# A change to a kernel

A Trainium2 kernel in raw Bass. Each change is traced through the code before it is run; then its result is given, and at the end why.

## The inputs

The reference program's inputs, by name, type and shape:

~~~text
x: float32 [64, 64, 128]
ctx_2048: float32 [64, 64, 256]
L0_xattn_w_qkv: float32 [384, 128]
L0_xattn_w_proj: float32 [128, 128]
L0_xattn_b_proj: float32 [128]
L0_ffn_router_w: float32 [8, 128]
L0_ffn_actor_w1: float32 [50, 128]
L0_ffn_actor_b1: float32 [50]
L0_ffn_actor_w2: float32 [6, 50]
L0_ffn_actor_b2: float32 [6]
L0_ffn_gate_w: float32 [8, 336, 128]
L0_ffn_up_w: float32 [8, 336, 128]
L0_ffn_down_w: float32 [8, 128, 336]
L1_xattn_Wq: float32 [128, 1024]
L1_xattn_Wkv: float32 [256, 2048]
L1_xattn_null_kv: float32 [2, 64]
L1_xattn_Wout: float32 [1024, 128]
L1_xattn_ln_scale: float32 [128]
L1_xattn_ln_bias: float32 [128]
L1_ffn_norm_weight: float32 [128]
L1_ffn_router_w: float32 [8, 128]
L1_ffn_sw1: float32 [128, 512]
L1_ffn_sb1: float32 [512]
L1_ffn_sw2: float32 [512, 128]
L1_ffn_sb2: float32 [128]
L1_ffn_ew1: float32 [8, 128, 512]
L1_ffn_eb1: float32 [8, 512]
L1_ffn_ew2: float32 [8, 512, 128]
L1_ffn_eb2: float32 [8, 128]
~~~

## The kernel

This version passes the check below. Parts that the changes do not touch are left out, as marked.

~~~python
from contextlib import ExitStack, contextmanager
from itertools import product
import numpy as np
import concourse.bass as bass
from concourse import mybir
F32 = mybir.dt.float32
F32R = mybir.dt.float32r
ALU = mybir.AluOpType
ACT = mybir.ActivationFunctionType
AX = mybir.AxisListType
P = 128
B, N, C = 64, 64, 128
UNITS = B * N // P
GROUP = 4
GROUPS = UNITS // GROUP
ROUTED = 5
COLS = GROUP * P
# ... lines 18 to 22 left out
BAND = FOUR * D0
# ... lines 24 to 27 left out
REST = HIDDEN0 - WHOLE * P
MIXED_AFTER = (0, 2, 4, 5, 7)
LN_EPS = 1e-5
ROW = C + 2
REGION = B * N
TILE = 512
TILES = 2 * B * N // TILE + E - 1
def chunk_plan():
    plan, mixed = [], []
    for m in range(len(MIXED_AFTER)):
        parts, at = [], m * P
        while at < (m + 1) * P:
            e, first = at // REST, at % REST
            count = min(REST - first, (m + 1) * P - at)
# ... lines 42 to 49 left out
class Earlier:
    def __init__(self):
        self.sems, self.held = [], ExitStack()
    def clear(self, eng, part=0, parts=1):
        for s in self.sems[part::parts]:
            eng.sem_clear(s)
    def replace(self, sems, held):
        self.held.close()
        self.sems, self.held = sems, held
@contextmanager
def stage(nc, earlier):
    with ExitStack() as ctx:
        taken, held = [], ExitStack()
        ctx.sem = lambda name: taken.append(held.enter_context(nc.semaphore(name))) or taken[-1]
# ... lines 64 to 67 left out
class Mark:
    def __init__(self, ctx, nc, name, per=1):
        self.sem, self.per = ctx.sem(name), per
    def credit(self, eng):
        eng.sem_inc(self.sem, 2 * self.per)
    def at(self, u, j=None):
        return u * self.per + (2 * self.per + (self.per if j is None else j))
class At:
    def __init__(self, k, j, lag, width):
        m = j - lag
        self.u, self.half = width * k + m, width // 2 * k + m // 2
        self.slot, self.slot4 = m % 2, m % 4
def pipeline(units, depth, step, width=2):
    for t in range(units + depth):
        step(lambda lag, t=t: At(t // width, t % width, lag, width), lambda lag, t=t: 0 <= t - lag < units)
def finish_stats(nc, ctx, tag, stats, mean, rstd, rms):
    var = ctx.enter_context(nc.sbuf_tensor(f"{tag}_var", [P, UNITS], F32))
    tmp = ctx.enter_context(nc.sbuf_tensor(f"{tag}_tmp", [P, 2, UNITS], F32))
    root = ctx.enter_context(nc.sbuf_tensor(f"{tag}_root", [P, UNITS], F32))
    chain = ctx.sem(f"{tag}_stat_steps")
    rooted = ctx.sem(f"{tag}_rooted")
    asked = ctx.sem(f"{tag}_root_asked")
    ready = ctx.sem(f"{tag}_stats_ready")
    def vector(dve):
        n = [0]
        def link(ins):
            n[0] += 1
            ins.then_inc(chain, 1)
            dve.wait_ge(chain, n[0])
        even_mean, even_m2 = stats[:, :, 1], stats[:, :, 2]
        odd_mean, odd_m2 = stats[:, :, 4], stats[:, :, 5]
        link(dve.tensor_tensor(mean[:, :], even_mean, odd_mean, ALU.add))
        link(dve.tensor_scalar(mean[:, :], mean[:, :], 0.5, None, ALU.mult))
        link(dve.tensor_tensor(tmp[:, 0, :], even_mean, odd_mean, ALU.subtract))
        link(dve.tensor_tensor(tmp[:, 0, :], tmp[:, 0, :], tmp[:, 0, :], ALU.mult))
        link(dve.tensor_tensor(tmp[:, 1, :], even_m2, odd_m2, ALU.add))
        link(dve.tensor_scalar(tmp[:, 1, :], tmp[:, 1, :], 1.0 / C, None, ALU.mult))
        link(dve.scalar_tensor_tensor(out=var[:, :], in0=tmp[:, 0, :], scalar=0.25, in1=tmp[:, 1, :],
                                      op0=ALU.mult, op1=ALU.add))
        if rms:
            link(dve.tensor_scalar(tmp[:, 0, :], var[:, :], LN_EPS, 1e-8, ALU.add, ALU.mult))
            dve.tensor_tensor(tmp[:, 0, :], tmp[:, 0, :], var[:, :], ALU.add).then_inc(asked, 1)
        else:
            dve.tensor_scalar(tmp[:, 0, :], var[:, :], LN_EPS, None, ALU.add).then_inc(asked, 1)
        dve.wait_ge(rooted, 1)
        dve.reciprocal(rstd[:, :], root[:, :]).then_inc(ready, 1)
    def scalar(act):
# ... lines 115 to 120 stand in the diff
    def __init__(self, nc, ctx, a):
        def split(name, shape):
            return [ctx.enter_context(nc.sbuf_tensor(f"b_{name}_{n}", shape, F32R)) for n in ("hi", "lo")]
        self.w_hi, self.w_lo = split("w", [P, 2, CHUNKS, P])
        self.wd_hi, self.wd_lo = split("wd", [P, CHUNKS, C])
        self.aw_hi, self.aw_lo = split("aw", [P, P])
        self.rw = ctx.enter_context(nc.sbuf_tensor("b_rw", [P, 2, E], F32R))
        flat = lambda t: t.rearrange("p s c -> p (s c)")
        wide = CHUNKS * P
        jobs = []
        for m in range(2):
            jobs += pieces(flat(self.w_hi[:, m, :, :]), flat(self.w_lo[:, m, :, :]), a["b_w"][m], wide // 3)
        jobs += pieces(flat(self.wd_hi[:, :, :]), flat(self.wd_lo[:, :, :]), a["b_wd"], wide // 3)
        jobs += pieces(self.rw[:, 0, :], self.rw[:, 1, :], a["b_rw"]) + pieces(self.aw_hi[:, :], self.aw_lo[:, :], a["b_aw1T"])
# ... lines 135 to 141 stand in the diff
        def ps(name, shape):
            return ctx.enter_context(nc.psum_tensor("a_" + name, shape, F32))
        def sem(name):
            return ctx.sem("a_" + name)
# ... lines 146 to 150 left out
        mean = sb("mean", [P, UNITS])
        rstd = sb("rstd", [P, UNITS])
        xn = sb("xn", [P, 2, C])
# ... lines 154 to 167 left out
        raw_w = sb("raw_w", [P, coming.SLOTS, coming.widest])
# ... lines 169 to 174 left out
        raw_ps = out_ps[:, 0, :, :]
        o_ps = out_ps[:, 1, :, :].rearrange("p g (t c) -> p (g t) c", t=4)
        loaded, first_stats, zeroed, y_begun = sem("loaded"), sem("first_stats"), sem("zeroed"), sem("y_begun")
# ... lines 178 to 183 stand in the diff
        v_in = [sem(f"v_in{s}") for s in range(2)]
        xn_done, biased = mark("xn_done"), mark("biased")
        xnT_ps_done, xnT_done = mark("xnT_ps_done"), mark("xnT_done")
# ... lines 187 to 193 left out
        vec_stats, act_stats, stats_ready = finish_stats(nc, ctx, "a", stats, mean, rstd, False)
        def head_values(t, r=slice(0, P)):
# ... lines 196 to 198 left out
        def raw_of(i):
            src = coming.jobs[i][2]
            return raw_w[0:src.shape[0], i % coming.SLOTS, 0:src.shape[1]]
        block = ctx.block()
        @block.sync
        def _(sp):
# ... lines 205 to 209 left out
            for dst, src in ((wqkv[:, :, :], w_qkvT), (wproj[:, :, :], w_projT), (bias_bc[:, :], b_proj),
                             (ident[:, :], consts["ident"]), (headmask[:, :], consts["headmask"])):
                sp.dma_start(dst, src).then_inc(loaded, 16)
            def step(at, on):
                if on(0):
                    a = at(0)
                    sp.wait_ge(scores_done.sem, scores_done.at(a.u - 2))
                    sp.dma_start(kT[:, a.slot, :, :].rearrange("p b k -> p (b k)")[:, N:3 * N],
                                 ctx_kT[:, bass.ds(a.u * P, P)]).then_inc(k_in[a.slot], 16)
                    sp.wait_ge(cv_done.sem, cv_done.at(a.u - 2))
                    sp.dma_start(cv[:, a.slot, :], ctx_v[:, bass.ds(a.u * P, P)]).then_inc(v_in[a.slot], 16)
# ... lines 221 to 223 left out
                    if not odd and 0 <= i < len(coming.jobs):
                        if i >= coming.SLOTS:
                            sp.wait_ge(w_lo_made, i - coming.SLOTS + 1)
                        sp.dma_start(raw_of(i), coming.jobs[i][2]).then_inc(w_landed[i % coming.SLOTS], 16)
            sp.wait_ge(blanked, 1)
            pipeline(UNITS, DEPTH, step, 4)
            sp.dma_start(rows[E * REGION:, :].rearrange("(p r) f -> p (r f)", p=P), blank[:, :]).then_inc(filled, 16)
            sp.wait_ge(filled, 16 * (UNITS + 1))
        @block.gpsimd
        def _(pool):
# ... lines 234 to 238 left out
            pool.wait_ge(loaded, 5 * 16)
            pool.wait_ge(zeroed, 1)
            def split(u):
                i, low = divmod(u - AFTER, 2)
                if 0 <= i < len(coming.jobs):
                    hi, lo, src = coming.jobs[i]
                    if low:
                        pool.wait_ge(w_hi_made, i + 1)
                        pool.tensor_tensor(lo, raw_of(i), hi.bitcast(F32), ALU.subtract).then_inc(w_lo_made, 1)
                    else:
                        pool.wait_ge(w_landed[i % coming.SLOTS], 16 * (i // coming.SLOTS + 1))
                        pool.tensor_tensor(hi, raw_of(i), zero[0:src.shape[0], 0:1].to_broadcast(list(src.shape)), ALU.subtract
                                           ).then_inc(w_hi_made, 1)
            def step(at, on):
# ... lines 253 to 259 left out
                pool.sem_inc(values_begun, 1)
# ... lines 261 to 264 left out
                pool.wait_ge(xn_done.sem, xn_done.at(u))
# ... lines 266 to 278 left out
        def _(act):
# ... lines 280 to 295 left out
            def queries(a):
                act.wait_ge(qkv_done.sem, qkv_done.at(a.u))
                act.wait_ge(qx_done.sem, qx_done.at(a.u - 2))
                act.activation(qT[:, a.slot, :], in_ps[:, 1, :], ACT.Copy,
                               scale=float(D0) ** -0.5).then_inc(qkv_out.sem, 1)
# ... lines 301 to 313 left out
            def step(at, on):
# ... lines 315 to 329 left out
                if on(0):
                    own_values(at(0))
# ... lines 332 to 343 stand in the diff
                      y_done):
                m.credit(pe)
            pe.wait_ge(loaded, 5 * 16)
            def scores(a):
# ... lines 348 to 351 left out
                for b, t, i in product(range(2), range(2), range(FOUR)):
                    rows = slice(i * BAND, (i + 1) * BAND)
                    m = pe.matmul(score_ps[:, i, b, t, :], qx[rows, a.slot, b, 2 * t:2 * t + 2, :].rearrange("p h q -> p (h q)"),
                                  kT[rows, a.slot, b, :], start=True, stop=True)
# ... lines 356 to 377 left out
            def turn_x(a, old):
                pe.wait_ge(xn_done.sem, xn_done.at(a.u))
                if old:
                    pe.wait_ge(resid_done.sem, resid_done.at(old.u))
                pe.transpose(in_ps[:, 0, :], xn[:, a.slot, :], ident[:, :]).then_inc(xnT_ps_done.sem, 1)
            def turn_outputs(a, new):
# ... lines 384 to 387 left out
                pe.transpose(y_ps, o[:, :, :, :].rearrange("p b r d -> p (b r d)"), ident[:, :]).then_inc(oT_ps_done.sem, 1)
# ... lines 389 to 396 left out
            def project_out(a, new):
# ... lines 398 to 400 left out
                pe.sem_inc(y_begun, 1)
# ... lines 402 to 431 left out
        def _(dve):
            for m in (xn_done, max_done, sub_done, recip_done, o_done, resid_done):
                m.credit(dve)
            for s in range(4):
                dve.wait_ge(x_loaded[s], 16)
                for u in range(s * UNITS // 4, (s + 1) * UNITS // 4):
                    m = dve.bn_stats(stats[:, u, :], x[:, u, :])
            m.then_inc(first_stats, 1)
            dve.wait_ge(first_stats, 1)
            vec_stats(dve)
            dve.wait_ge(stats_ready, 1)
            def shift(a, b):
# ... lines 444 to 447 left out
                dve.wait_ge(max_done.sem, max_done.at(a.u, b + 1))
                dve.wait_ge(probT_ps_done.sem, probT_ps_done.at(a.u - 1, b + 1))
# ... lines 450 to 455 stand in the diff
                    dve.wait_ge(oT_ps_done.sem, oT_ps_done.at(a.u - 1))
                dve.reciprocal(recip[:, b, :], o_ps[:, :, D0]).then_inc(recip_done.sem, 1)
# ... lines 458 to 461 left out
            def step(at, on):
                if on(0):
                    a = at(0)
                    dve.wait_ge(xnT_ps_done.sem, xnT_ps_done.at(a.u - 2))
                    dve.tensor_scalar(xn[:, a.slot, :], x[:, bass.ds(a.u, 1), :].rearrange("p a f -> p (a f)"),
                                      mean[:, bass.ds(a.u, 1)], rstd[:, bass.ds(a.u, 1)],
                                      ALU.subtract, ALU.mult).then_inc(xn_done.sem, 1)
                if on(1):
                    shift(at(1), 0)
                if on(2):
                    normalise(at(2), 0)
                if on(1):
# ... lines 474 to 479 stand in the diff
                    dve.wait_ge(y_done.sem, y_done.at(a.u))
                    dve.wait_ge(biased.sem, biased.at(a.u))
# ... lines 482 to 488 stand in the diff
    def __init__(self, ctx, name):
        self.sem = ctx.sem(name)
    def credit(self, eng):
        eng.sem_inc(self.sem, self.AHEAD)
    def at(self, n):
        return self.AHEAD + n
class Routing:
    def __init__(self, nc, ctx):
        def sb(name, shape, dt=F32):
            return ctx.enter_context(nc.sbuf_tensor("route_" + name, shape, dt))
        self.sums = sb("sums", [P, 2, P], F32R)
        self.before = sb("before", [P, E, E])
        self.first_row = sb("first_row", [P, E])
        self.ids = sb("ids", [P, 2, UNITS])
        self.in_group = sb("in_group", [P, E])
        self.seen = sb("seen", [P, E], F32R)
        self.dest = sb("dest", [P, 2, GROUP], mybir.dt.int32)
        self.pay = sb("pay", [P, 2, GROUP, ROW])
class SplitWeights:
    def __init__(self, nc, ctx, tag, jobs, nth, raw=None, slots=3):
        self.jobs, self.slots, self.nth = jobs, slots, nth
        widest = max(src.shape[1] for _, _, src in jobs)
        self.raw = (ctx.enter_context(nc.sbuf_tensor(f"{tag}_raw", [P, self.slots, widest], F32)) if raw is None
                    else raw[:, 0:self.slots * widest].rearrange("p (s n) -> p s n", n=widest))
        self.landed = [ctx.sem(f"{tag}_w_landed{s}") for s in range(self.slots)]
        self.hi_made = ctx.sem(f"{tag}_w_hi")
        self.pool_split, self.dve_split = ctx.sem(f"{tag}_w_pool"), ctx.sem(f"{tag}_w_dve")
    def source(self, i):
        rows, n = self.jobs[i][2].shape
# ... lines 518 to 528 left out
    def scalar(self, act, first, last):
        for i in range(first, last):
            act.wait_ge(self.landed[i % self.slots], 16 * (i // self.slots + 1))
            act.activation(self.jobs[i][0], self.source(i), ACT.Copy).then_inc(self.hi_made, 1)
    def rest(self, eng, first, last, is_pool):
        for i in range(first, last):
            if (i % self.nth == self.nth - 1) == is_pool:
                hi, lo, _ = self.jobs[i]
                eng.wait_ge(self.hi_made, i + 1)
                eng.tensor_tensor(lo, self.source(i), hi.bitcast(F32), ALU.subtract
                                  ).then_inc(self.pool_split if is_pool else self.dve_split, 1)
    def share(self, s, steps):
        n = len(self.jobs)
        return n * s // steps, n * (s + 1) // steps
def pieces(hi, lo, src, most=1024):
# ... lines 544 to 550 stand in the diff
    MATS = 2
    ZG, ZU = 3, 2
    LAG = 4
# ... lines 554 to 557 left out
    TOTAL = GROUPS * S
# ... lines 559 to 573 left out
    with stage(nc, earlier) as ctx:
        def sb(name, shape, dt=F32):
            return ctx.enter_context(nc.sbuf_tensor(tag + name, shape, dt))
        def ps(name, shape):
            return ctx.enter_context(nc.psum_tensor(tag + name, shape, F32))
        def sem(name):
            return ctx.sem(tag + name)
        def tally(name):
# ... lines 582 to 589 stand in the diff
        h_hi, h_lo = (sb(f"h_{n}", [P, HS, COLS], F32R) for n in ("hi", "lo"))
        gw, gm = sb("gw", [P, WS, COLS]), sb("gm", [P, len(mixed_tiles), COLS])
        yT = sb("yT", [P, 2, COLS])
# ... lines 593 to 600 left out
        aw_hi, aw_lo = held.aw_hi, held.aw_lo
# ... lines 602 to 606 left out
        small = ((ab1[:, :], a["b_ab1"]), (aw2[:, :], a["b_aw2T"]), (ab2[:, :], a["b_ab2"]),
                 (kcode[:, :], a["kcode"]), (before[:, :, :], a["before"]))
        zg_ps, zu_ps = ps("zg", [P, ZG, COLS]), ps("zu", [P, ZU, COLS])
# ... lines 610 to 616 stand in the diff
        exp_done, scored, scT_ps_done, scT_done = (tally(n) for n in ("exp", "scored", "scT_ps", "scT"))
        r_step = sem("r_step")
        gate_done, up_done, sg_done, weighed = (tally(n) for n in ("gate", "up", "sg", "weighed"))
        h_done, hi_done, lo_done, down_done = (tally(n) for n in ("h", "hi", "lo", "down"))
        copied, fin_ps_done, resid_done = tally("copied"), tally("fin_ps"), tally("resid")
        stored = sem("stored")
        c_landed = [sem(f"c_landed{s}") for s in range(2)]
# ... lines 624 to 630 stand in the diff
            g, rest = divmod(n - offset, S)
            return g if rest == 0 and 0 <= g < GROUPS else None
        def unit_tiles(g):
# ... lines 634 to 640 left out
        def _(sp):
            for dst, src in small:
                sp.dma_start(dst, src).then_inc(loaded, 16)
            def from_dram(dst, g, e):
                return sp.dma_start(dst, gates[g:g + 1, e, :].to_broadcast([dst.shape[0], COLS]))
            for g in range(GROUPS):
                sp.wait_ge(scT_done.sem, scT_done.at(g + 1))
                sp.dma_start(gates[g, :, :], scT[:, g % 2, :]).then_inc(stored, 16)
                sp.wait_ge(stored, 16 * (g + 1))
                for i in range(len(gate_tiles)):
# ... lines 651 to 658 left out
                    else:
# ... lines 660 to 663 left out
                        for e, _, count in PLAN[s]:
                            from_dram(gm[row:row + count, n, :], g, e).then_inc(gm_in[n], 16)
                            row += count
                for i in range(2 * g, 2 * g + 2):
                    if i < len(coming.jobs):
                        if i >= 2:
                            sp.wait_ge(c_lo_made, 2 * (i - 1))
                        sp.dma_start(coming.raw[:, i % 2, :], coming.jobs[i][2]).then_inc(c_landed[i % 2], 16)
# ... lines 672 to 674 left out
        def _(pool):
# ... lines 676 to 678 left out
            def split(n):
# ... lines 680 to 682 left out
                if 0 <= piece < len(coming.jobs) and rest < 20 and not odd and q < 4:
# ... lines 684 to 686 left out
                    src = coming.raw[:, piece % 2, cols]
                    if low:
                        pool.wait_ge(c_hi_made, 2 * piece + half + 1)
                        pool.tensor_tensor(lo[:, cols], src, hi[:, cols].bitcast(F32), ALU.subtract).then_inc(c_lo_made, 1)
                    else:
                        pool.wait_ge(c_landed[piece % 2], 16 * (piece // 2 + 1))
                        pool.tensor_tensor(hi[:, cols], src, zero[:, 0:1].to_broadcast([P, coming.PIECE]), ALU.subtract
                                           ).then_inc(c_hi_made, 1)
            for n in ticks:
                split(n)
                m = n - 1
                if 0 <= m < TOTAL:
                    pool.wait_ge(hi_done.sem, hi_done.at(m + 1))
                    pool.wait_ge(down_done.sem, down_done.at(m + 1 - HS))
                    pool.tensor_tensor(h_lo[:, m % HS, :], h[:, m % HF, :], h_hi[:, m % HS, :].bitcast(F32), ALU.subtract
                                       ).then_inc(lo_done.sem, 1)
        @block.scalar
# ... lines 704 to 710 stand in the diff
                    act.wait_ge(down_done.sem, down_done.at((g + 1) * S))
                    act.wait_ge(fin_ps_done.sem, fin_ps_done.at(g - 1))
# ... lines 713 to 717 left out
                if 0 <= m < TOTAL:
                    act.wait_ge(h_done.sem, h_done.at(m + 1))
# ... lines 720 to 727 stand in the diff
                        last = act.activation(xn[:, i, :], x[:, u, :], ACT.Identity, scale=rstd[:, u:u + 1],
                                              bias=shift[:, u:u + 1])
                    last.then_inc(xn_done.sem, 1)
                g = due(n, hook["xT"])
                if g is not None:
# ... lines 733 to 736 left out
                if g is not None:
                    act.wait_ge(soft_done.sem, soft_done.at(g + 1))
                    act.activation(probs[:, :, :], probs[:, :, :], ACT.Exp).then_inc(exp_done.sem, 1)
                    act.wait_ge(loaded, 16 * len(small))
                    act.wait_ge(hidden_done.sem, hidden_done.at(g + 1))
                    act.wait_ge(logits_done.sem, logits_done.at(g))
                    act.activation(ah[:, :], t_ps[0:AH, :], ACT.Gelu_apprx_tanh, bias=ab1[:, 0:1]).then_inc(gelu_done.sem, 1)
                g = due(n, hook["scT"])
                if g is not None:
# ... lines 746 to 751 stand in the diff
                      fin_ps_done):
                m.credit(pe)
# ... lines 754 to 774 left out
            for n in ticks:
                g = due(n, hook["xT"])
                if g is not None:
                    pe.wait_ge(xn_done.sem, xn_done.at(g + 1))
# ... lines 779 to 797 left out
                if g is not None:
                    pe.wait_ge(copied.sem, copied.at(g + 1))
                    pe.wait_ge(gelu_done.sem, gelu_done.at(min(g + 3, GROUPS)))
                    pe.wait_ge(scT_done.sem, scT_done.at(min(g + 2, GROUPS)))
# ... lines 802 to 806 left out
                if g is not None:
                    pe.wait_ge(loaded, 16 * len(small))
# ... lines 809 to 815 left out
                if g is not None:
# ... lines 817 to 819 left out
                    for i in range(GROUP):
                        m = pe.transpose(t_ps[0:E, i * P:(i + 1) * P], score[:, i, :], ident[:, :])
# ... lines 822 to 825 left out
                    down(n - LAG)
        @block.vector
# ... lines 828 to 837 stand in the diff
                ins.then_inc(r_step, 1)
                dve.wait_ge(r_step, count[0])
# ... lines 840 to 842 left out
            first = before[:, :, :].unsqueeze(1).to_broadcast([P, GROUP, E, E])
            wide_k = lambda t: t.unsqueeze(2).to_broadcast([P, GROUP, KMAX])
            over = lambda t: t.unsqueeze(1).to_broadcast([P, GROUP, KMAX])
            def softmax(g):
# ... lines 847 to 853 left out
                dve.tensor_tensor(probs[:, :, :], probs[:, :, :], wide(red[:, :]), ALU.subtract).then_inc(soft_done.sem, 1)
            def ranks(g, n):
# ... lines 856 to 860 left out
                if n == 1:
                    if g == 0:
                        dve.wait_ge(loaded, 16 * len(small))
# ... lines 864 to 904 left out
            for n in ticks:
# ... lines 906 to 909 left out
                if g is not None:
                    dve.wait_ge(xhi_done.sem, xhi_done.at(g + 1))
                    dve.wait_ge(up_done.sem, up_done.at((g - 1) * S if g else 0))
                    dve.tensor_tensor(x_lo[:, g % 2, :], t_ps[:, :], x_hi[:, g % 2, :].bitcast(F32),
                                      ALU.subtract).then_inc(xlo_done.sem, 1)
                g = due(n, hook["soft"])
                if g is not None:
                    softmax(g)
                g = due(n, FINISH)
                if g is not None:
# ... lines 920 to 922 left out
                for k, offset in enumerate(hook["ranks"]):
                    g = due(n, offset)
                    if g is not None:
                        ranks(g, k)
                for k, offset in enumerate(hook["choose"]):
# ... lines 928 to 968 stand in the diff
        def split(name, shape):
            return [ctx.enter_context(nc.sbuf_tensor(f"c_{name}_{n}", shape, F32R)) for n in ("hi", "lo")]
        self.wq_hi, self.wq_lo = split("wq", [P, PAIRS, P])
        self.wk_hi, self.wk_lo = split("wk", [P, 2, PAIRS, P])
        self.wv_hi, self.wv_lo = split("wv", [P, 2, H * D1])
        flat = lambda t: t.rearrange("p r c -> p (r c)")
        self.jobs = pieces(flat(self.wq_hi[:, :, :]), flat(self.wq_lo[:, :, :]), a["c_wq"], 2 * self.PIECE)
        for cc in range(2):
            self.jobs += pieces(flat(self.wk_hi[:, cc, :, :]), flat(self.wk_lo[:, cc, :, :]), a["c_wk"][cc], 2 * self.PIECE)
        for cc in range(2):
            self.jobs += pieces(self.wv_hi[:, cc, :], self.wv_lo[:, cc, :], a["c_wv"][cc], 2 * self.PIECE)
        self.raw = raw[:, 0:4 * self.PIECE].rearrange("p (s n) -> p s n", s=2)
def attention1(nc, earlier, x, stats, ident, a, route, dest_rows, held, norms):
    with stage(nc, earlier) as ctx:
        def sb(name, shape, dt=F32):
            return ctx.enter_context(nc.sbuf_tensor("c_" + name, shape, dt))
        def ps(name, shape):
            return ctx.enter_context(nc.psum_tensor("c_" + name, shape, F32))
        def sem(name):
            return ctx.sem("c_" + name)
        def tally(name):
            return Tally(ctx, "c_" + name)
        def split(name, shape):
# ... lines 992 to 1003 left out
        mean, rstd, shift = sb("mean", [P, UNITS]), sb("rstd", [P, UNITS]), sb("shift", [P, UNITS])
        xn = sb("xn", [P, 4, C])
# ... lines 1006 to 1044 left out
        loaded, zeroed, shifted, negated = sem("loaded"), sem("zeroed"), sem("shifted"), sem("negated")
# ... lines 1046 to 1060 left out
        vec_stats, act_stats, stats_ready = finish_stats(nc, ctx, "c_s", stats, mean, rstd, False)
# ... lines 1062 to 1095 left out
        def _(sp):
# ... lines 1097 to 1101 left out
            for dst, src in small:
                sp.dma_start(dst, src).then_inc(loaded, 16)
# ... lines 1104 to 1113 left out
        def _(pool):
# ... lines 1115 to 1118 left out
            def split_context(w):
                if is_unit(w):
# ... lines 1121 to 1124 left out
                    pool.tensor_tensor(c_hi[:, p % 2, :, cols], craw[:, p % 2, :, cols],
                                       zero[:, 0:1].unsqueeze(2).to_broadcast([P, CC, P]), ALU.subtract).then_inc(hi_c.sem, 1)
                    pool.wait_ge(hi_c.sem, hi_c.at(w + 1))
                    pool.tensor_tensor(c_lo[:, p % 2, :, cols], craw[:, p % 2, :, cols],
                                       c_hi[:, p % 2, :, cols].bitcast(F32), ALU.subtract).then_inc(lo_c.sem, 1)
            def scale(w, i):
# ... lines 1131 to 1136 left out
            def scale_y(w):
                if is_unit(w) and w % GROUP == GROUP - 1 and w < UNITS - 1:
# ... lines 1139 to 1141 left out
                    pool.wait_ge(loaded, 16 * len(small))
# ... lines 1143 to 1151 left out
            def compare(g):
# ... lines 1153 to 1156 left out
                pool.tensor_tensor(ge[:, :, :, :], by_j, by_e, ALU.subtract).then_inc(compared.sem, 1)
# ... lines 1158 to 1164 left out
            def route_on_pool(n):
                if n == 0:
# ... lines 1167 to 1169 left out
                    pool.tensor_tensor(route.sums[:, :, :].rearrange("p n f -> p (n f)"), sums_raw,
                                       zero[:, 0:1].to_broadcast([P, 2 * P]), ALU.subtract).then_inc(rw_made, 1)
# ... lines 1172 to 1194 left out
        def _(act):
# ... lines 1196 to 1199 left out
            def normalise(w):
                if is_unit(w):
                    act.wait_ge(shifted, 1)
                    act.wait_ge(turned_x.sem, turned_x.at(w - 3))
                    act.activation(xn[:, w % 4, :], x[:, w, :], ACT.Identity, scale=rstd[:, w:w + 1],
                                   bias=shift[:, w:w + 1]).then_inc(normed.sem, 1)
# ... lines 1206 to 1211 left out
            def queries_out(u, i):
                if is_qk(u):
# ... lines 1214 to 1216 left out
                    act.activation(qx[:, p % 2, r:r + 2, :].rearrange("p r t -> p (r t)"), p_ps[:, i, :], ACT.Copy,
                                   scale=float(D1) ** -0.5).then_inc(q_out.sem, 1)
            def keys_out(u, i):
                if is_qk(u):
# ... lines 1221 to 1224 left out
                    act.activation(kx[:, p % 2, r:r + 2, :].rearrange("p r t -> p (r t)"), p_ps[:, i, :], ACT.Identity,
                                   bias=less_nk[:, 0:1]).then_inc(k_out.sem, 1)
            def null_prob(w):
                if is_unit(w):
                    act.wait_ge(clipped.sem, clipped.at(w + 1))
                    act.wait_ge(added.sem, added.at(w - 1))
                    act.activation(p0[:, w % 2, :, :], top[:, w % 2, :, :], ACT.Exp, scale=-1.0).then_inc(p0_done.sem, 1)
# ... lines 1232 to 1248 left out
            def out_turned(w):
# ... lines 1250 to 1252 left out
                if is_unit(w) and w % 2 == 0:
# ... lines 1254 to 1256 left out
                    act.activation(yT[:, :], yT_ps, ACT.Identity, bias=y_null[:, 0:1]).then_inc(y_out.sem, 1)
            def roots(w):
                if is_unit(w) and w % GROUP == GROUP - 1:
                    g = w // GROUP
                    act.wait_ge(var_done.sem, var_done.at(g + 1))
                    act.activation(y_root[:, :], y_var[:, :], ACT.Sqrt).then_inc(root_done.sem, 1)
                    if 1 <= g <= ROUTED:
                        act.wait_ge(r_var_done.sem, r_var_done.at(g))
                        act.wait_ge(r_scaled.sem, r_scaled.at(g - 1))
                        act.activation(r_root[:, :], r_var[:, :], ACT.Sqrt).then_inc(r_root_done.sem, 1)
# ... lines 1267 to 1270 left out
            def fill(g):
# ... lines 1272 to 1274 left out
                for u in range(GROUP):
                    for i in range(2):
                        m = act.activation(pay[:, i, u, 2:], x[:, g * GROUP + u, :], ACT.Identity, scale=r_rstd[:, g % 2, u:u + 1],
                                           bias=r_shift[:, g % 2, u:u + 1])
# ... lines 1279 to 1305 left out
        def _(pe):
# ... lines 1307 to 1352 left out
            def scores(w):
                if is_unit(w):
# ... lines 1355 to 1358 left out
                    for r in range(PAIRS):
                        for b in range(2):
                            for par in range(2):
                                rows, at = head_rows[par], w % 2 * P + b * N
# ... lines 1363 to 1444 left out
        def _(dve):
# ... lines 1446 to 1477 left out
            def subtract(w):
# ... lines 1479 to 1506 left out
            count = [0]
            def link(ins):
                count[0] += 1
                ins.then_inc(y_step, 1)
                dve.wait_ge(y_step, count[0])
# ... lines 1512 to 1561 left out
            chain = [0]
# ... lines 1563 to 1597 left out
            def choose(g):
                ahead = ge[:, :, :, :].rearrange("p u e j -> p u (e j)")
                beats = gt[:, :, :, :].rearrange("p u e j -> p u (e j)")
                first = route.before[:, :, :].rearrange("p e j -> p (e j)").unsqueeze(1).to_broadcast([P, GROUP, E * E])
# ... lines 1602 to 1685 left out
def sorted_experts(nc, earlier, x, stats, ident, a, rows, planes, out, route, norms):
    tag = "d_"
    CH = 4
# ... lines 1689 to 1697 left out
    PAY, XN = 3, 3
    W = 2 * CH * P
    with stage(nc, earlier) as ctx:
        def sb(name, shape, dt=F32):
            return ctx.enter_context(nc.sbuf_tensor(tag + name, shape, dt))
        def ps(name, shape):
            return ctx.enter_context(nc.psum_tensor(tag + name, shape, F32))
        def sem(name):
            return ctx.sem(tag + name)
# ... lines 1707 to 1714 left out
        sums, before, first_row, ids, in_group, seen = (route.sums, route.before, route.first_row, route.ids, route.in_group,
                                                        route.seen)
# ... lines 1717 to 1719 left out
        mean, rstd = norms.mean, norms.rstd
        xn = sb("xn", [P, XN, GROUP, C])
# ... lines 1722 to 1763 left out
        loaded, norm_in = sem("loaded"), sem("norm_in")
        xn_done, xT_done, xhi_done, xlo_done = (tally(n) for n in ("xn", "xT", "xhi", "xlo"))
# ... lines 1766 to 1786 left out
        last_part = slice(norms.FIRST_PART, UNITS)
# ... lines 1788 to 1818 left out
        def bias(k, c):
# ... lines 1820 to 1940 left out
        def _(act):
# ... lines 1942 to 1957 left out
            def hidden(s):
                k, c = divmod(s, CH)
                if s < CH * JOBS and not on_dve(k, c):
                    act.wait_ge(z_done.sem, z_done.at(s + 1))
                    act.wait_ge(lo_done.sem, lo_done.at(s + 1 - HF))
                    act.activation(h[:, s % HF, :], z_ps[:, s % ZS, :], ACT.Relu,
                                   bias=bias(k, c)).then_inc(h_act.sem, 1)
# ... lines 1965 to 1996 left out
            def step(k, c):
                weights.scalar(act, *share(k, c))
                if c == 0:
# ... lines 2000 to 2002 left out
                    act.activation(y_sb[:, j % 2, :], y_ps[:, j % 2, :], ACT.Identity,
                                   bias=bias(j, CH)).then_inc(y_done.sem, 1)
# ... lines 2005 to 2010 left out
        def _(pe):
# ... lines 2012 to 2066 left out
            def turn_shared(i):
                pe.wait_ge(xn_done.sem, xn_done.at(i + 1))
                pe.wait_ge(xlo_done.sem, xlo_done.at(job_of(i)))
                turn(t_ps, lambda u: xn[:, i % XN, u, :]).then_inc(xT_done.sem, 1)
# ... lines 2071 to 2119 left out
        def _(dve):
# ... lines 2121 to 2124 left out
            def link(ins, chain):
                steps[chain] += 1
                ins.then_inc(chain, 1)
                dve.wait_ge(chain, steps[chain])
            def normalise(g):
# ... lines 2130 to 2136 left out
                m.then_inc(xn_done.sem, 1)
# ... lines 2138 to 2149 left out
            def choose(g, c):
# ... lines 2151 to 2153 left out
                first = before[:, :, :].unsqueeze(1).to_broadcast([P, GROUP, E, E])
# ... lines 2155 to 2212 left out
            def low(s):
# ... lines 2214 to 2220 left out
                if 0 <= q < CH * JOBS:
                    dve.wait_ge(hi_done.sem, hi_done.at(q + 1))
                    dve.wait_ge(down_done.sem, down_done.at(q + 1 - HS))
                    dve.tensor_tensor(h_lo[:, q % HS, :], h[:, q % HF, :], h_hi[:, q % HS, :].bitcast(F32),
                                      ALU.subtract).then_inc(lo_done.sem, 1)
            def drain():
# ... lines 2227 to 2232 left out
                dve.wait_ge(loaded, 16 * len(small))
# ... lines 2234 to 2311 left out
            for i in range(BY_POOL + len(SUMS_AT), GROUPS):
                join(i)
def program(nc, a, rows, gates, planes, out):
    with ExitStack() as ctx:
        earlier = Earlier()
        x = ctx.enter_context(nc.sbuf_tensor("x_resid", [P, UNITS, C], F32))
        stats = ctx.enter_context(nc.sbuf_tensor("x_stats", [P, UNITS, 6], F32))
        ident = ctx.enter_context(nc.sbuf_tensor("identity", [P, P], F32))
        headmask = ctx.enter_context(nc.sbuf_tensor("headmask", [P, FOUR], F32))
        route = Routing(nc, ctx)
        norms = Norms(nc, ctx)
        with ExitStack() as last_two:
# ... lines 2324 to 2332 stand in the diff
            @block.sync
            def _(sp):
                earlier.clear(sp, 0, 5)
            @block.scalar
            def _(act):
                earlier.clear(act, 1, 5)
            @block.vector
            def _(dve):
                earlier.clear(dve, 2, 5)
            @block.gpsimd
            def _(pool):
                earlier.clear(pool, 3, 5)
            @block.tensor
            def _(pe):
                earlier.clear(pe, 4, 5)
        earlier.replace([], ExitStack())
# ... lines 2349 to 2405 left out
def kernel(**inputs):
# ... lines 2407 to 2412 left out
    rows = nc.dram_tensor("rows_dram", (E * REGION + TILE, ROW), F32, kind="Internal").ap()
    gates = nc.dram_tensor("gates_dram", (GROUPS, E, COLS), F32, kind="Internal").ap()
# ... lines 2415 to 2419 left out
~~~

## The check

Each version is built for the chip and then run in the instruction-level simulator with its race detector on. The run must end, and the outputs must be finite and agree with the reference within bounds. A version can fail by a data race, a semaphore race, a deadlock, NaN or inf, wrong values, a read of memory that it has not written, or a refusal by the build. The simulator fills memory that was never written with NaN and refuses most reads of bytes that still belong to an earlier tile.

## Change 1, to the kernel above

~~~diff
--- before.py
+++ after.py
@@ -115,6 +115,56 @@
         act.wait_ge(asked, 1)
         act.activation(root[:, :], tmp[:, 0, :], ACT.Sqrt).then_inc(rooted, 1)
     return vector, scalar, ready
+class Norms:
+    FIRST_PART = UNITS - GROUP
+    def __init__(self, nc, ctx, name="norms_", rms=True):
+        def sb(part, shape):
+            return ctx.enter_context(nc.sbuf_tensor(name + part, shape, F32))
+        self.rms = rms
+        self.mean, self.rstd, self.var, self.root = (sb(n, [P, UNITS]) for n in ("mean", "rstd", "var", "root"))
+        if not rms:
+            self.shift, self.xn = sb("shift", [P, UNITS]), sb("xn", [P, GROUP, C])
+        self.tmp = sb("tmp", [P, 2, UNITS])
+    def vector(self, dve, stats, part, chain, count, asked, rooted, ready, split=False):
+        def link(ins):
+            count[0] += 1
+            ins.then_inc(chain, 1)
+            dve.wait_ge(chain, count[0])
+        mean, var = self.mean[:, part], self.var[:, part]
+        first, second = self.tmp[:, 0, part], self.tmp[:, 1, part]
+        even_mean, even_m2 = stats[:, part, 1], stats[:, part, 2]
+        odd_mean, odd_m2 = stats[:, part, 4], stats[:, part, 5]
+        link(dve.tensor_tensor(mean, even_mean, odd_mean, ALU.add))
+        link(dve.tensor_scalar(mean, mean, 0.5, None, ALU.mult))
+        link(dve.tensor_tensor(first, even_mean, odd_mean, ALU.subtract))
+        link(dve.tensor_tensor(first, first, first, ALU.mult))
+        link(dve.tensor_tensor(second, even_m2, odd_m2, ALU.add))
+        link(dve.tensor_scalar(second, second, 1.0 / C, None, ALU.mult))
+        link(dve.scalar_tensor_tensor(out=var, in0=first, scalar=0.25, in1=second, op0=ALU.mult, op1=ALU.add))
+        if self.rms:
+            link(dve.tensor_scalar(first, var, LN_EPS, 1e-8, ALU.add, ALU.mult))
+            dve.tensor_tensor(first, first, var, ALU.add).then_inc(asked, 1)
+        else:
+            dve.tensor_scalar(first, var, LN_EPS, None, ALU.add).then_inc(asked, 1)
+        if split:
+            return
+        self.vector_end(dve, part, chain, count, rooted, ready)
+    def vector_end(self, dve, part, chain, count, rooted, ready):
+        def link(ins):
+            count[0] += 1
+            ins.then_inc(chain, 1)
+            dve.wait_ge(chain, count[0])
+        mean, rstd, root = (t[:, part] for t in (self.mean, self.rstd, self.root))
+        dve.wait_ge(rooted, 1)
+        if self.rms:
+            dve.reciprocal(rstd, root).then_inc(ready, 1)
+        else:
+            link(dve.reciprocal(rstd, root))
+            dve.scalar_tensor_tensor(out=self.shift[:, part], in0=mean, scalar=-1.0, in1=rstd, op0=ALU.mult, op1=ALU.mult
+                                     ).then_inc(ready, 1)
+    def scalar(self, act, part, asked, rooted):
+        act.wait_ge(asked, 1)
+        act.activation(self.root[:, part], self.tmp[:, 0, part], ACT.Sqrt).then_inc(rooted, 1)
 class ExpertWeights:
     PIECE = CHUNKS * P * 3 // 8
     SLOTS = 4
@@ -135,7 +185,7 @@
         self.jobs = jobs
         self.widest = wide // 3
 def attention0(nc, earlier, x, stats, ident, headmask, x_in, w_qkvT, w_projT, b_proj, ctx_kT, ctx_v, consts,
-               rows, coming):
+               rows, coming, lead):
     with stage(nc, earlier) as ctx:
         def sb(name, shape, dt=F32):
             return ctx.enter_context(nc.sbuf_tensor("a_" + name, shape, dt))
@@ -178,6 +228,9 @@
         values_begun = sem("values_begun")
         w_landed = [sem(f"w_landed{s}") for s in range(coming.SLOTS)]
         w_hi_made, w_lo_made = sem("w_hi_made"), sem("w_lo_made")
+        stats_taken = sem("stats_taken")
+        lead_steps, lead_asked, lead_rooted, lead_ready = (sem(n) for n in ("lead_steps", "lead_asked", "lead_rooted",
+                                                                             "lead_ready"))
         blanked, filled = sem("blanked"), sem("filled")
         x_loaded = [sem(f"x_loaded{s}") for s in range(4)]
         k_in = [sem(f"k_in{s}") for s in range(2)]
@@ -332,12 +385,18 @@
                     queries(at(0))
                 if on(2):
                     copy_raw(at(2), 1)
+                    if at(2).u == UNITS - 1:
+                        lead.scalar(act, slice(0, lead.FIRST_PART), lead_asked, lead_rooted)
                 if on(0):
                     own_keys(at(0))
                 if on(1):
                     exps(at(1), 1)
                     copy_probs(at(1), 0)
             pipeline(UNITS, DEPTH, step, 4)
+            act.wait_ge(lead_ready, 1)
+            for i in range(GROUP):
+                act.activation(lead.xn[:, i, :], x[:, i, :], ACT.Identity, scale=lead.rstd[:, i:i + 1],
+                               bias=lead.shift[:, i:i + 1])
         @block.tensor
         def _(pe):
             for m in (xnT_ps_done, qkv_done, scores_done, probT_ps_done, pv_done, turned, oT_ps_done,
@@ -450,6 +509,7 @@
                 dve.tensor_tensor(prob[:, b, :, :].rearrange("p (i t) k -> p i t k", t=2), score_ps[:, :, b, :, :],
                                   by_band(top[:, b, :]).unsqueeze(3).to_broadcast([P, FOUR, 2, KEYS0]),
                                   ALU.subtract).then_inc(sub_done.sem, 1)
+            lead_count = [0]
             def normalise(a, b):
                 dve.wait_ge(turned.sem, turned.at(a.u, b + 1))
                 if b == 0:
@@ -474,6 +534,12 @@
                     shift(at(1), 1)
                 if on(2):
                     normalise(at(2), 1)
+                    if at(2).u == UNITS - 2:
+                        dve.wait_ge(stats_taken, UNITS - GROUP)
+                        lead.vector(dve, stats, slice(0, lead.FIRST_PART), lead_steps, lead_count, lead_asked, lead_rooted,
+                                    lead_ready, True)
+                    if at(2).u == UNITS - 1:
+                        lead.vector_end(dve, slice(0, lead.FIRST_PART), lead_steps, lead_count, lead_rooted, lead_ready)
                 if on(3):
                     a = at(3)
                     xu = x[:, bass.ds(a.u, 1), :].rearrange("p a f -> p (a f)")
@@ -482,7 +548,7 @@
                     dve.tensor_tensor(xu, y_ps, xu, ALU.add).then_inc(resid_done.sem, 1)
                     dve.wait_ge(resid_done.sem, resid_done.at(a.u))
                     dve.bn_stats(stats[:, bass.ds(a.u, 1), :].rearrange("p a s -> p (a s)"),
-                                 x[:, bass.ds(a.u, 1), :].rearrange("p a f -> p (a f)"))
+                                 x[:, bass.ds(a.u, 1), :].rearrange("p a f -> p (a f)")).then_inc(stats_taken, 1)
             pipeline(UNITS, DEPTH, step, 4)
 class Tally:
     AHEAD = 8
@@ -544,7 +610,7 @@
     n = src.shape[1]
     return [(hi[:, i:min(i + most, n)], lo[:, i:min(i + most, n)], src[:, i:min(i + most, n)])
             for i in range(0, n, most)]
-def experts(nc, earlier, x, stats, ident, a, gates, held, coming):
+def experts(nc, earlier, x, stats, ident, a, gates, held, coming, lead):
     tag = "b_"
     S = CHUNKS
     PLAN = chunk_plan()
@@ -582,8 +648,7 @@
             return Tally(ctx, tag + name)
         w_hi, w_lo, wd_hi, wd_lo, rw = held.w_hi, held.w_lo, held.wd_hi, held.wd_lo, held.rw
         before = sb("before", [P, E, E])
-        mean, rstd, shift = sb("mean", [P, UNITS]), sb("rstd", [P, UNITS]), sb("shift", [P, UNITS])
-        xn = sb("xn", [P, GROUP, C])
+        rstd, shift, xn = lead.rstd, lead.shift, lead.xn
         x_hi, x_lo = (sb(f"x_{n}", [P, 2, COLS], F32R) for n in ("hi", "lo"))
         uw = sb("uw", [P, 2, COLS])
         h = sb("h", [P, HF, COLS])
@@ -610,7 +675,7 @@
         y_ps = ps("y", [P, COLS])
         t_ps, l_ps = ps("t", [P, COLS]), ps("l", [P, COLS])
         logit_ps = l_ps[:, 0:GROUP * 2 * E].rearrange("p (u n e) -> p u n e", n=2, e=E)
-        loaded, shifted = sem("loaded"), sem("shifted")
+        loaded = sem("loaded")
         xn_done, xT_ps_done, xhi_done, xlo_done = (tally(n) for n in ("xn", "xT_ps", "xhi", "xlo"))
         router_done, summed, max_done, soft_done = (tally(n) for n in ("router", "summed", "max", "soft"))
         hidden_done, gelu_done, logits_done, al_done = (tally(n) for n in ("hidden", "gelu", "logits", "al"))
@@ -624,7 +689,9 @@
         c_hi_made, c_lo_made = sem("c_hi_made"), sem("c_lo_made")
         gw_in = [sem(f"gw_in{i}") for i in range(WS)]
         gm_in = [sem(f"gm_in{i}") for i in range(len(mixed_tiles))]
-        vec_stats, act_stats, stats_ready = finish_stats(nc, ctx, tag + "s", stats, mean, rstd, False)
+        lead_steps, lead_asked, lead_rooted, lead_ready = (sem(n) for n in ("lead_steps", "lead_asked", "lead_rooted",
+                                                                             "lead_ready"))
+        last_part = slice(lead.FIRST_PART, UNITS)
         block = ctx.block()
         ticks = range(-START, TOTAL + FINISH - S + 5)
         def due(n, offset):
@@ -704,7 +771,6 @@
         def _(act):
             for m in (xn_done, xhi_done, gelu_done, exp_done, scT_done, sg_done, hi_done, copied):
                 m.credit(act)
-            act_stats(act)
             for n in ticks:
                 g = due(n, READ)
                 if g is not None:
@@ -720,8 +786,11 @@
                     act.wait_ge(down_done.sem, down_done.at(m + 1 - HS))
                     act.activation(h_hi[:, m % HS, :], h[:, m % HF, :], ACT.Copy).then_inc(hi_done.sem, 1)
                 g = due(n, hook["norm"])
-                if g is not None:
-                    act.wait_ge(shifted, 1)
+                if g == 0:
+                    act.sem_inc(xn_done.sem, 1)
+                elif g is not None:
+                    if g == GROUPS - 1:
+                        act.wait_ge(lead_ready, 1)
                     act.wait_ge(xT_ps_done.sem, xT_ps_done.at(g))
                     for i in range(GROUP):
                         u = g * GROUP + i
@@ -746,6 +815,8 @@
                     act.wait_ge(scT_ps_done.sem, scT_ps_done.at(g + 1))
                     act.wait_ge(weighed.sem, weighed.at((g - 1) * S if g else 0))
                     act.activation(scT[:, g % 2, :], t_ps[0:E, :], ACT.Copy).then_inc(scT_done.sem, 1)
+                    if g == 0:
+                        lead.scalar(act, last_part, lead_asked, lead_rooted)
         @block.tensor
         def _(pe):
             for m in (xT_ps_done, router_done, hidden_done, logits_done, scT_ps_done, gate_done, up_done, down_done,
@@ -828,10 +899,6 @@
         def _(dve):
             for m in (xlo_done, summed, soft_done, max_done, al_done, scored, h_done, weighed, resid_done):
                 m.credit(dve)
-            vec_stats(dve)
-            dve.wait_ge(stats_ready, 1)
-            dve.scalar_tensor_tensor(out=shift[:, :], in0=mean[:, :], scalar=-1.0, in1=rstd[:, :], op0=ALU.mult,
-                                     op1=ALU.mult).then_inc(shifted, 1)
             count = [0]
             def link(ins):
                 count[0] += 1
@@ -928,41 +995,13 @@
                     g = due(n, offset)
                     if g is not None:
                         choose(g, k)
+                        if g == 0 and k == 2:
+                            lead.vector(dve, stats, last_part, lead_steps, [0], lead_asked, lead_rooted, lead_ready)
                 g = due(n, FINISH + 4)
                 if g is not None:
                     dve.wait_ge(resid_done.sem, resid_done.at(g + 1))
                     for i in range(GROUP):
                         dve.bn_stats(stats[:, g * GROUP + i, :], x[:, g * GROUP + i, :])
-class Norms:
-    FIRST_PART = UNITS - GROUP
-    def __init__(self, nc, ctx):
-        def sb(name, shape):
-            return ctx.enter_context(nc.sbuf_tensor("norms_" + name, shape, F32))
-        self.mean, self.rstd, self.var, self.root = (sb(n, [P, UNITS]) for n in ("mean", "rstd", "var", "root"))
-        self.tmp = sb("tmp", [P, 2, UNITS])
-    def vector(self, dve, stats, part, chain, count, asked, rooted, ready):
-        def link(ins):
-            count[0] += 1
-            ins.then_inc(chain, 1)
-            dve.wait_ge(chain, count[0])
-        mean, rstd, var, root = (t[:, part] for t in (self.mean, self.rstd, self.var, self.root))
-        first, second = self.tmp[:, 0, part], self.tmp[:, 1, part]
-        even_mean, even_m2 = stats[:, part, 1], stats[:, part, 2]
-        odd_mean, odd_m2 = stats[:, part, 4], stats[:, part, 5]
-        link(dve.tensor_tensor(mean, even_mean, odd_mean, ALU.add))
-        link(dve.tensor_scalar(mean, mean, 0.5, None, ALU.mult))
-        link(dve.tensor_tensor(first, even_mean, odd_mean, ALU.subtract))
-        link(dve.tensor_tensor(first, first, first, ALU.mult))
-        link(dve.tensor_tensor(second, even_m2, odd_m2, ALU.add))
-        link(dve.tensor_scalar(second, second, 1.0 / C, None, ALU.mult))
-        link(dve.scalar_tensor_tensor(out=var, in0=first, scalar=0.25, in1=second, op0=ALU.mult, op1=ALU.add))
-        link(dve.tensor_scalar(first, var, LN_EPS, 1e-8, ALU.add, ALU.mult))
-        dve.tensor_tensor(first, first, var, ALU.add).then_inc(asked, 1)
-        dve.wait_ge(rooted, 1)
-        dve.reciprocal(rstd, root).then_inc(ready, 1)
-    def scalar(self, act, part, asked, rooted):
-        act.wait_ge(asked, 1)
-        act.activation(self.root[:, part], self.tmp[:, 0, part], ACT.Sqrt).then_inc(rooted, 1)
 class ProjectionWeights:
     PIECE = 256
     def __init__(self, nc, ctx, a, raw):
@@ -2324,9 +2363,10 @@
             projections = ProjectionWeights(nc, last_two, a, route.pay[:, :, :, :].rearrange("p n u f -> p (n u f)"))
             with ExitStack() as first_two:
                 units = ExpertWeights(nc, first_two, a)
+                lead = Norms(nc, first_two, "lead_", False)
                 attention0(nc, earlier, x, stats, ident, headmask, a["x"], a["a_wqkvT"], a["a_wprojT"], a["a_bproj"],
-                           a["a_ctx_kT"], a["a_ctx_v"], a, rows, units)
-                experts(nc, earlier, x, stats, ident, a, gates, units, projections)
+                           a["a_ctx_kT"], a["a_ctx_v"], a, rows, units, lead)
+                experts(nc, earlier, x, stats, ident, a, gates, units, projections, lead)
             attention1(nc, earlier, x, stats, ident, a, route, rows, projections, norms)
         sorted_experts(nc, earlier, x, stats, ident, a, rows, planes, out, route, norms)
         with nc.Block() as block:
~~~

### Trace

1. Hunks in order.
- `Norms` moves up and gains `name`, `rms`, `shift`, `xn`, `split` and `vector_end`.
- `attention0` takes `lead`, and five semaphores are added: `stats_taken`, `lead_steps`, `lead_asked`, `lead_rooted`, `lead_ready`.
- Its ACT stream gains `lead.scalar` at lag 2 and, after the pipeline, four activations into `lead.xn`.
- Its DVE stream gains `lead.vector` (unit 30), `lead.vector_end` (unit 31) and an increment on `bn_stats`.
- `experts` takes `rstd, shift, xn` from `lead` and drops `shifted`, `finish_stats`, `act_stats` and `vec_stats`.
- Its ACT norm for g=0 becomes a bare `sem_inc`, g=7 waits for `lead_ready`, and `lead.scalar` follows `scT` of g=0. Its DVE calls `lead.vector` after `choose(0, 2)`.
- `program` builds `lead` in `first_two`.

2. Constants: UNITS = 64*64/128 = 32, GROUP = 4, GROUPS = 8, FIRST_PART = 28. Hence `slice(0, 28)` is done in `attention0` and `last_part` = 28..31 in `experts`. With width 4, `At.u` = 4k + j - lag = t - lag.

3. Old callers of `Norms`: `Norms(nc, ctx)` gives the same names through `name="norms_"`. With `rms` true and `split` false, `vector` issues the same eight links and the `asked` add, then `vector_end` waits `rooted` and issues `reciprocal ... then_inc(ready, 1)`. The instruction order is that of the removed class. Closed.

4. Are the 28 rows of `stats` final when `lead.vector` reads them? At t=0 nothing of lag 3 runs; at t=3 unit 0 gives `stats_taken` = 1; at t=31 unit 28 gives 29. At t=32, lag 2 is unit 30, and `dve.wait_ge(stats_taken, UNITS - GROUP)` needs 28. The increments come only from DVE `bn_stats`, and the Trainium skill's PSUM page says the VectorE queue is strict FIFO, so 28 means units 0..27 are done. Twenty-nine increments are queued ahead of the wait, so it cannot starve. Unit 28's bytes lie outside the slice, as do those of units 29..31 later. Closed by the wait.

5. The links in `lead.vector`. Seven `link` calls take `lead_steps` from 1 to 7, each with a wait, as the VectorE page requires for a same-engine read after write. The last `tensor_scalar(first, var, ...)` increments `lead_asked`. It overwrites `first` in place, whose last reader was the linked `scalar_tensor_tensor`. `vector_end` links `reciprocal` at count 8, because `lead_count` is the same list, then `shift` reads `rstd` after that wait. `mean` was linked at 2. All operands are fp32 SBUF tiles starting at partition 0. Closed.

6. Does the handshake in `attention0` cycle? At t=32 DVE issues `lead_asked` after `normalise(30, 1)`, which waits `turned` for unit 30. At t=33 ACT issues `copy_raw(31, 1)`, then waits `lead_asked`, and `rooted` follows. DVE at t=33 first does `normalise(31, 1)`, whose input passes through `copy_raw(31, 1)`, which stands ahead of `lead.scalar` on ACT. Then it waits `lead_rooted`. ACT's wait rests on DVE work of t=32 only, and unit 31's raw copy precedes it. No cycle in printed lines. DVE lag 3 for units 30 and 31 follows; ACT waits for nothing of theirs before `rooted`. Is `lead_ready` reached? It is issued at t=33, before DVE's last residual at t=34, and ACT waits for it after its pipeline. Closed.

7. The four activations read `x[:, 0..3, :]`. The writer is the residual `tensor_tensor(xu, y_ps, xu)`. For u=0, `resid_done.at(0)` = 3 = credit 2 + 1; DVE waits it before `bn_stats`, which increments `stats_taken`, which is waited before the chain leading to `lead_ready`. So ACT's read follows transitively. DVE's later writes are to units 30 and 31. `lead.rstd` and `lead.shift` columns 0..3 are written before `lead_ready`. Ordered.

8. These activations carry no increment; can PE in `experts` read `lead.xn` early? PE waits `xn_done.at(1)` = 9: credit 8 plus `act.sem_inc(xn_done.sem, 1)`. That increment is a sequencer one and, by the PSUM page, is not a completion signal. Ordering therefore rests on the end of the `attention0` block. Lines 64 to 67 (`stage`, `ctx.block`) are left out. Evidence from the printed code: `attention0` previously ended with `bn_stats` without an increment, whose rows `vec_stats` read in the next stage with no wait, while within a stage every DVE pair is linked; stages also reuse SBUF, and the last block in `program` clears the previous stage's semaphores from five engines. All of that needs a block exit that drains and joins the engines. On that reading the access is ordered; it is the riskiest one.

9. `xn_done` counts: g=0 gives 9, then each `last.then_inc` adds one, so g=1 gives 10 = `at(2)` and g=7 gives 16 = `at(8)`. The increments are all on ACT, with the `sem_inc` first. Overwrite of `xn` by g=1 still waits `xT_ps_done.at(1)`, so PE's g=0 transposes are finished. The wait dropped for g=0, `at(0)`, was met by the credit.

10. Removed `shifted`: who covers groups 1..6? Units 4..27 have `rstd` and `shift` from the previous stage. Group 7 uses 28..31 and waits `lead_ready`, set by DVE after `shift[:, 28:32]`. The later writes touch columns 28..31 only, disjoint from the columns ACT reads meanwhile. `bn_stats` at FINISH + 4 writes units 28..31 only for g=7, long after the linked chain consumed them. Closed.

11. Could DVE in `experts` hang at `wait_ge(rooted, 1)`? ACT does `lead.scalar` after the g=0 `scT` copy, which waits `scT_ps_done.at(1)`, from PE's transpose of `score`, which rests on DVE's choosing. This holds if `choose(0, 2)` or an earlier call issues `scored`. The body of `choose` and `hook["choose"]` are left out, so the last index cannot be read. At g=0 these are lead-in ticks; `weighed.at(0)` is credit. No cycle is shown; a modest risk stays.

12. Space: `lead` is 5*128 + 2048 + 256 = 2944 bytes per partition. `experts` drops 3*128 + 2048 + 512 = 2944, so it is level; `attention0` grows by 2944, and its total cannot be formed. Semaphores: +5 in `attention0`, +4 and -5 in `experts`. Names differ by the `a_` and `b_` prefixes.

13. Weighing: no printed line fails. The riskiest new access is PE's read of `lead.xn` for g=0, closed by the block boundary; next is DVE's wait for `rooted` after `choose(0, 2)`, with lines unseen. The forecast is a pass, with a hang as the leading alternative.

Verdict before the run: it passes the check (chance of passing: 82 in 100).

### Result

The version passed the check. It also gave the right result on a Trainium2 chip.

## Why change 1 passed

A near version deadlocked:

~~~text
DeadlockException: Deadlock detected!
simulate(): machine quiescent with 9 timeline(s) still parked — deadlock:
  Core 0: PE waits for DVE, DVE waits for ACT, ACT waits for PE.
  Core 0: PE is stuck at I-4929 (Matmult, kernel.py:438): a_resid (Sem148) is 31 and must be >= 32. DVE I-5840 (TensorTensor, kernel.py:535) would add 1, but comes 3 instructions after I-5835, where DVE is stuck; 2 more instructions would add to it.
  Core 0: DVE is stuck at I-5835 (Reciprocal, kernel.py:153): a_lead_rooted (Sem114) is 0 and must be >= 1. ACT I-1708 (Activation, kernel.py:158) would add 1, but comes 10 instructions after I-1695, where ACT is stuck.
[cut]
~~~

From that version to this one (the hunks that bear on the fault; one other is left out):

~~~diff
--- before.py
+++ after.py
@@ -126,10 +126,10 @@
             self.shift, self.xn = sb("shift", [P, UNITS]), sb("xn", [P, GROUP, C])
         self.tmp = sb("tmp", [P, 2, UNITS])
-    def vector(self, dve, stats, part, chain, count, asked, rooted, ready):
+    def vector(self, dve, stats, part, chain, count, asked, rooted, ready, split=False):
         def link(ins):
             count[0] += 1
             ins.then_inc(chain, 1)
             dve.wait_ge(chain, count[0])
-        mean, rstd, var, root = (t[:, part] for t in (self.mean, self.rstd, self.var, self.root))
+        mean, var = self.mean[:, part], self.var[:, part]
         first, second = self.tmp[:, 0, part], self.tmp[:, 1, part]
         even_mean, even_m2 = stats[:, part, 1], stats[:, part, 2]
@@ -147,4 +147,13 @@
         else:
             dve.tensor_scalar(first, var, LN_EPS, None, ALU.add).then_inc(asked, 1)
+        if split:
+            return
+        self.vector_end(dve, part, chain, count, rooted, ready)
+    def vector_end(self, dve, part, chain, count, rooted, ready):
+        def link(ins):
+            count[0] += 1
+            ins.then_inc(chain, 1)
+            dve.wait_ge(chain, count[0])
+        mean, rstd, root = (t[:, part] for t in (self.mean, self.rstd, self.root))
         dve.wait_ge(rooted, 1)
         if self.rms:
@@ -527,5 +537,8 @@
                     if at(2).u == UNITS - 2:
                         dve.wait_ge(stats_taken, UNITS - GROUP)
-                        lead.vector(dve, stats, slice(0, lead.FIRST_PART), lead_steps, [0], lead_asked, lead_rooted, lead_ready)
+                        lead.vector(dve, stats, slice(0, lead.FIRST_PART), lead_steps, lead_count, lead_asked, lead_rooted,
+                                    lead_ready, True)
+                    if at(2).u == UNITS - 1:
+                        lead.vector_end(dve, slice(0, lead.FIRST_PART), lead_steps, lead_count, lead_rooted, lead_ready)
                 if on(3):
                     a = at(3)
~~~

Most fragile is where DVE waits for ACT's root. That wait, `dve.wait_ge(rooted, 1)`, is now in `vector_end`, called when `at(2).u == UNITS - 1` (t=33). `lead.vector(..., True)` at t=32 returns after the instruction that increments `lead_asked`.

In the near version the wait stood inside `vector` at t=32, ahead of the lag-3 residual of unit 29. The message shows this: `a_lead_rooted` is 0, and the DVE TensorTensor that would add to `a_resid`, I-5840, comes 3 instructions behind the stuck Reciprocal I-5835. With credit 2, `a_resid` 31 means 29 residuals, units 0 to 28; the 32 that PE's Matmult I-4929 needs is `resid_done.at(29)`. ACT is parked at I-1695, waiting for PE, 10 instructions before the Activation I-1708 that would set `rooted`. ACT issues that activation only at t=33.

With the wait at t=33, unit 29's residual is already issued, so PE can go on and ACT reaches its root. The ACT instruction that waits for PE is not printed; it is likely in t=33. The deciding rule is from the message and the code: a wait on an in-order queue must not precede work that its own signal depends on.

The trace in hindsight. Step 6 decided it, placing `rooted` at t=33 on both engines. It says ACT waits for nothing of DVE's lag 3 for units 30 and 31, which the pass bears out, but it never traced PE's need for unit 29's residual, issued at t=32 before the wait. That is the link the near run exposes.

One slip: step 5, "It overwrites `first` in place": the instruction reads `var` and writes `first`.

Step 8 inferred from printed code what the left-out lines of the block exit do, step 11 left `choose` and its hook open, and step 12 could not form a total. The pass settles these for the check: no race, hang or space refusal arose. The chip run gave the right result.

To carry over. When a request and its answering wait are put into a software pipeline, check which later work of the waiting engine the answering engine needs, through a third engine too, before it can issue the answer.
